# A change to a kernel

A Trainium2 kernel in raw Bass. Each change is traced through the code before it is run; then its result is given, and at the end why.

## The kernel

This version passes the check below. Parts that the changes do not touch are left out, as marked.

~~~python
from contextlib import ExitStack
import concourse.bass as bass
from concourse import mybir
F32 = mybir.dt.float32
BF16 = mybir.dt.bfloat16
U8 = mybir.dt.uint8
U32 = mybir.dt.uint32
ALU = mybir.AluOpType
ACT = mybir.ActivationFunctionType
AX = mybir.AxisListType
B, S, C = 16, 100, 256
SC, CC = 361, 192
NH, D = 16, 16
G = C // 128
HG = NH // G
SCALE = D ** -0.5
EPS = 1e-5
KEYS = (120, 120, 121)
KSTEP = 120
HI, LO = 128, CC - 128
# ... lines 21 to 29 left out
VW = 32
E, F, TOP = 8, 1024, 2
FT = F // 128
W2A = 4
FIX = 256.0
ROUND = 1.5 * 2.0 ** 23
SEG = 64.0
LIM = 4.0 * FIX
QUAD = 4
class Shared:
    pass
def setup_phase(nc, t, sh):
    with ExitStack() as ctx:
        def sb(name, shape, dt=F32):
            return ctx.enter_context(nc.sbuf_tensor(name, shape, dt))
        def sem(name):
            return ctx.enter_context(nc.semaphore(name))
        wq_rows = sb("wq_rows", [128, G, C])
# ... lines 48 to 50 left out
        gates = sb("gates", [128, 4])
        eb1_rows = sb("eb1_rows", [E * FT, 128])
        fb1_rows = sb("fb1_rows", [FT, 128])
        stats = sb("stats0", [S, B, 6])
        ps = ctx.enter_context(nc.psum_tensor("ps_setup", [128, 4, 512], F32))
        weights_loaded = sem("weights_loaded")
        loaded = sem("small_loaded")
        x_loaded = sem("x_loaded")
        ident_made = sem("ident_made")
# ... lines 60 to 67 stand in the diff
                sp.dma_start(wq_rows[:], t["Wq"].rearrange("(g p) c -> p g c", p=128)).then_inc(weights_loaded, 16)
                sp.dma_start(wkv_rows[:], t["Wkv"].rearrange("(g p) c -> p g c", p=128))\
                    .then_inc(weights_loaded, 16)
                sp.dma_start(mask_u8[:], t["mask"]).then_inc(loaded, 16)
                sp.dma_start(gates[:, 0:2], t["g_xattn"].partition_broadcast(128)).then_inc(loaded, 16)
                sp.dma_start(gates[:, 2:4], t["g_ffn"].partition_broadcast(128)).then_inc(loaded, 16)
                sp.dma_start(eb1_rows[:], t["e_b1"].rearrange("e (f p) -> (e f) p", p=128)).then_inc(loaded, 16)
                sp.dma_start(fb1_rows[:], t["f_b1"].rearrange("(f p) -> f p", p=128)).then_inc(loaded, 16)
                for tile, w in ((sh.wk1, t["w_k"]), (sh.wv1, t["w_v"])):
                    sp.dma_start(tile[0:HI, 0, :], w[0:HI, :]).then_inc(sh.later, 16)
                    sp.dma_start(tile[0:LO, 1, :], w[HI:CC, :]).then_inc(sh.later, 16)
                sp.dma_start(sh.wk1[LO:LO + 1, 1, :], t["b_k"].unsqueeze(0)).then_inc(sh.later, 16)
                sp.dma_start(sh.wv1[LO:LO + 1, 1, :], t["b_v"].unsqueeze(0)).then_inc(sh.later, 16)
# ... lines 81 to 86 left out
            def _(pool):
# ... lines 88 to 90 left out
                for m in (sh.ident, sh.identb):
                    pool.affine_select(out=m[:], in_=m[:], compare_op=ALU.not_equal, fill=1.0, base=0,
                                       pattern=[[-1, 128]], channel_multiplier=1).then_inc(ident_made, 1)
            @block.scalar
# ... lines 95 to 109 stand in the diff
                pe.wait_ge(ident_made, 4)
                for c in range(G):
                    for o in range(G):
                        pe.transpose(ps[:, 0, (c * G + o) * 128:(c * G + o + 1) * 128],
                                     wq_rows[:, o, c * 128:(c + 1) * 128], sh.ident[:]).then_inc(turned, 1)
                for n in range(2 * G):
                    pe.transpose(ps[0:HI, 1, n * 128:(n + 1) * 128], wkv_rows[:, n, 0:HI], sh.ident[:])\
                        .then_inc(turned, 1)
                    pe.transpose(ps[0:LO, 2, n * 128:(n + 1) * 128], wkv_rows[:, n, HI:CC], sh.ident[:])\
                        .then_inc(turned, 1)
                pe.wait_ge(mask_cast, 1)
                pe.transpose(ps[0:S, 3, 0:B], mask_f[:], sh.ident[0:B, 0:B]).then_inc(turned, 1)
                pe.transpose(ps[:, 3, 64:64 + E * FT], eb1_rows[:], sh.ident[0:E * FT, 0:E * FT]).then_inc(turned, 1)
                pe.transpose(ps[:, 3, 192:192 + FT], fb1_rows[:], sh.ident[0:FT, 0:FT]).then_inc(turned, 1)
            @block.vector
            def _(dve):
                dve.memset(sh.ones[:], 1.0)
                dve.memset(sh.wk0[LO:LO + 1, 1, :], 0.0)
                dve.memset(sh.wv0[LO:LO + 1, 1, :], 0.0)
                dve.memset(sh.gelu_bias[:, 0:1], -ROUND * SEG / FIX)
                dve.memset(sh.gelu_bias[:, 1:2], -ROUND * SEG / FIX + SEG / FIX)
# ... lines 131 to 133 left out
                for b in range(B):
                    dve.wait_ge(stats_done, b + 1)
                    dve.bn_aggr(sh.mv[:, b, :], stats[:, b, :])
                dve.wait_ge(loaded, 5 * 16)
                dve.tensor_copy(mask_f[:], mask_u8[:]).then_inc(mask_cast, 1)
                dve.wait_ge(turned, 4 + 8 + 3)
                dve.tensor_copy(sh.keep[:], ps[0:S, 3, 0:B])
# ... lines 141 to 156 stand in the diff
    first_layer = layer == 0
    wq, wk, wv = (sh.wq0, sh.wk0, sh.wv0) if first_layer else (sh.wq1, sh.wk1, sh.wv1)
    with ExitStack() as ctx:
        def sb(name, shape, dt=F32):
            return ctx.enter_context(nc.sbuf_tensor(f"{name}_{layer}", shape, dt))
        def psum(name, shape):
            return ctx.enter_context(nc.psum_tensor(f"{name}_{layer}", shape, F32))
        def sem(name):
            return ctx.enter_context(nc.semaphore(f"{name}_{layer}"))
        context = sb("context", [128, 2, 3, CC])
        ctxT = sb("ctxT", [128, 2, SC])
        xn = sb("xn", [S, C])
# ... lines 169 to 184 left out
        mv_now = sb("mv_now", [S, 2])
        if not first_layer:
            oT = sb("oT", [128, G, S])
            biased = sb("biased", [S, C])
# ... lines 189 to 194 left out
        tick = sh.tick
# ... lines 196 to 222 left out
        st_made = sem("st_made")
        exp_done = sem("exp_done")
        pv_done = sem("pv_done")
        oT4_made = sem("oT4_made")
        o_turned = sem("o_turned")
# ... lines 228 to 238 stand in the diff
        ORDER = [g * HG + hh for hh in range(HG) for g in range(G)]
        def run(step, eng):
            step(0, 0, 0, True, True, False, False)
            step(1, 1, 0, True, True, True, False)
            with eng.Fori(1, B // 2 - 1) as pair:
                for par in range(2):
                    step(2 * pair + par, par, pair, True, True, True, True)
            step(B - 2, 0, B // 2 - 1, True, True, True, True)
            step(B - 1, 1, B // 2 - 1, False, True, True, True)
            step(B, 0, B // 2, False, False, True, True)
            step(B + 1, 1, B // 2, False, False, False, True)
        with nc.Block() as block:
            @block.sync
            def _(sp):
# ... lines 253 to 258 left out
                def fill_stack(n, par, half, scores_before):
                    sp.wait_ge(st_made, scores_before)
                    sp.sem_inc(tick, 1)
# ... lines 262 to 265 left out
                def parts_ready(n):
                    for part, times in ((q_cut, 4), (repeated, 3), (k2_made, 1), (k3_made, 1)):
                        sp.wait_ge(part, times * (n + 1))
                        sp.sem_inc(tick, 1)
# ... lines 270 to 275 left out
                def step(b, par, pair, project, rows, attend, finish):
                    if project and pair is not B // 2 - 1:
                        sp.wait_ge(cT_made, 2 * (b + 1))
                        sp.sem_inc(tick, 1)
                        load_context(b + 2, par)
                    if attend:
                        sp.wait_ge(m_in[1 - par], 16 * (pair + par))
                        sp.sem_inc(tick, 1)
                    if rows:
                        extra_loads(sp, par, pair)
                    if project:
                        parts_ready(b + 1)
                        for half in range(2):
                            before = EXP * (b - 1) + (half + 1) * EXP // 2 if attend else 0
                            fill_stack(b + 1, 1 - par, half, before)
                run(step, sp)
            @block.gpsimd
            def _(pool):
# ... lines 294 to 302 left out
                def step(b, par, pair, project, rows, attend, finish):
                    if project:
                        third_k(b + 1)
                run(step, pool)
            @block.scalar
            def _(act):
# ... lines 309 to 341 left out
                def step(b, par, pair, project, rows, attend, finish):
                    if rows:
                        if finish:
                            act.wait_ge(pv_done, P_BUFS + CHUNKS * (b - 1))
                        read_v(b, par)
                    if attend:
                        act.wait_ge(mT_ps, b)
                        act.activation(mT[:], a_ps[0:3 * NH, 1, :].bitcast(BF16)[:, 0:S], ACT.Copy)\
                            .then_inc(mT_made, 1)
                        act.wait_ge(mT_made, b)
                        act.dma_start(stack[1 - par][SROWS:MROWS, :, 0:S], mT[:]).then_inc(m_in[1 - par], 16)
                    if project:
                        read_turned(b + 1)
                        for half in range(2):
                            act.wait_ge(stacked[par][half], HALF * (pair + 1))
                        act.sem_inc(tick, 1)
                        first_k(b + 1)
                    for c in range(CHUNKS):
                        if attend:
                            exponentials(b - 1, c)
                        if project and c == 0:
                            second_k(b + 1)
                    if finish and not first_layer:
                        act.wait_ge(oT_ps, b - 1)
                        act.activation(oT[:].rearrange("p g s -> p (g s)"), a_ps[:, 1, 0:G * S], ACT.Copy)\
                            .then_inc(oT_made, 1)
                run(step, act)
            @block.tensor
            def _(pe):
# ... lines 371 to 383 left out
                def turn_xn(n):
                    pe.wait_ge(xn_made, n + 1)
                    for g in range(G):
                        last = pe.transpose(a_ps[:, 0, g * S:(g + 1) * S], xn[:, g * 128:(g + 1) * 128],
                                            sh.ident[0:S, 0:S])
                    last.then_inc(xnT_ps, 1)
                def turn_context_hi(n, par, pair):
                    pe.wait_ge(ctx_in[par], 32 * (pair + 1))
                    pe.sem_inc(tick, 1)
                    for kt, rows in enumerate(KEYS):
                        last = pe.transpose(a_ps[:, 1, kt * KSTEP:kt * KSTEP + rows], context[0:rows, par, kt, 0:HI],
                                            sh.ident[0:rows, 0:rows])
                    last.then_inc(cT_ps, 1)
                def turn_context_lo(n, par):
                    pe.wait_ge(xnT_made, n + 1)
                    pe.sem_inc(tick, 1)
                    for kt, rows in enumerate(KEYS):
                        last = pe.transpose(a_ps[0:LO, 0, kt * KSTEP:kt * KSTEP + rows],
# ... lines 402 to 470 left out
                def step(b, par, pair, project, rows, attend, finish):
# ... lines 472 to 551 left out
            def _(dve):
# ... lines 553 to 581 left out
                def cut_q(n, piece):
# ... lines 583 to 588 left out
                    if piece == 1:
                        dve.tensor_tensor(qrest[:], qf[:], q_slot[0], ALU.subtract).then_inc(q_cut, 1)
                    elif piece == 2:
                        dve.sem_inc(tick, 1)
                        dve.tensor_copy(q_slot[1], qrest[:]).then_inc(q_cut, 1)
                    else:
                        dve.tensor_tensor(q_slot[2], qrest[:], q_slot[1], ALU.subtract).then_inc(q_cut, 1)
                def repeat_parts(n):
# ... lines 597 to 601 left out
                    dve.sem_inc(tick, 1)
# ... lines 603 to 608 left out
                def read_sums(n):
                    dve.wait_ge(pv_done, P_BUFS + CHUNKS * (n + 1))
                    dve.wait_ge(o_turned, n)
                    dve.sem_inc(tick, 1)
                    dve.tensor_copy(oT4[:], o_ps[:, 0:CHUNKS * S]).then_inc(oT4_made, 1)
                def normalise_sums(n):
                    dve.wait_ge(o_turned, n + 1)
                    per_head = a_ps[0:S, 0, :].rearrange("p (h w) -> p h w", w=VW)
                    dve.reciprocal(rden[:], per_head[:, :, D]).then_inc(rden_made, 1)
                    dve.wait_ge(rden_made, n + 1)
                    dve.tensor_tensor(o[:].rearrange("p (g hh d) -> p hh g d", g=G, d=D),
                                      per_head[:, :, 0:D].rearrange("p (hh g) d -> p hh g d", g=G),
                                      rden[:].rearrange("p (hh g) -> p hh g", g=G).unsqueeze(3)
                                      .to_broadcast([S, HG, G, D]), ALU.mult).then_inc(o_made, 1)
                    dve.wait_ge(o_made, n + 1)
                def add_to_x(n, piece):
                    steps = 3 * n
                    if piece == 0 and not first_layer:
# ... lines 627 to 634 stand in the diff
                    elif piece == 2:
                        dve.wait_ge(x_steps, steps + 1)
                        dve.sem_inc(tick, 1)
                        dve.bn_stats(stats[:], sh.x[:, n, :]).then_inc(x_steps, 1)
                    elif piece == 3:
                        dve.wait_ge(x_steps, steps + 2)
                        dve.sem_inc(tick, 1)
# ... lines 642 to 648 stand in the diff
                        dve.wait_ge(m_steps, 4 * n)
                    h = ORDER[i]
                    dve.tensor_reduce(rowmax[:, h:h + 1], rows_ps[0:S, i % ROW_BANKS, 0:SC], AX.X, ALU.max)\
                        .then_inc(rows_free, 1)
                def cut_max(n):
                    steps = 4 * n
                    dve.wait_ge(rows_free, ROW_BANKS + NH * (n + 1))
                    dve.wait_ge(mT_ps, n)
                    dve.tensor_scalar(mparts[:, 0, :], rowmax[:], -1.0, None, ALU.mult).then_inc(m_steps, 1)
                    dve.wait_ge(m_steps, steps + 1)
                    dve.scalar_tensor_tensor(out=mrest[:], in0=rowmax[:], scalar=-1.0, in1=mparts[:, 0, :],
                                             op0=ALU.mult, op1=ALU.subtract).then_inc(m_steps, 1)
                    dve.wait_ge(m_steps, steps + 2)
                    dve.tensor_copy(mparts[:, 1, :], mrest[:]).then_inc(m_steps, 1)
                    dve.wait_ge(m_steps, steps + 3)
                    dve.tensor_tensor(mparts[:, 2, :], mrest[:], mparts[:, 1, :], ALU.subtract).then_inc(m_steps, 1)
# ... lines 665 to 670 left out
                def step(b, par, pair, project, rows, attend, finish):
# ... lines 672 to 713 left out
def normalise_all(nc, sh, ctx, block_name, xnT_all, xn4, tr_ps, mean_to=None):
# ... lines 715 to 718 left out
    if mean_to is not None:
        mean_made = ctx.enter_context(nc.semaphore(f"{block_name}_mean_made"))
        share_made = ctx.enter_context(nc.semaphore(f"{block_name}_share_made"))
        share = ctx.enter_context(nc.sbuf_tensor(f"{block_name}_share", [S, 1], F32))
# ... lines 723 to 730 left out
    def on_vector(dve):
        if mean_to is not None:
            dve.memset(share[:], 1.0 / S).then_inc(share_made, 1)
        rstd_vector(dve)
        def one(pair, bank, first):
            if not first:
                dve.wait_ge(xn_turned, pair - 1)
            for j in range(2):
                b = 2 * pair + j
                dve.tensor_scalar(xn4[:, 2 * bank + j, :], sh.x[:, b, :], sh.mv[:, b, 0:1],
                                  sh.rstd[:, bass.ds(b, 1)], ALU.subtract, ALU.mult).then_inc(xn_made, 1)
        run(one, dve)
    def on_tensor(pe):
        if mean_to is not None:
            pe.wait_ge(share_made, 1)
        def one(pair, bank, first):
# ... lines 747 to 750 left out
            for j in range(2):
                pe.wait_ge(xn_made, 2 * pair + j + 1)
                pe.sem_inc(sh.tick, 1)
                for g in range(G):
                    rows = xn4[:, 2 * bank + j, g * 128:(g + 1) * 128]
                    at = (g * 2 + j) * S
                    last = pe.transpose(tr_ps[:, bank, at:at + S], rows, sh.ident[0:S, 0:S])
                    if mean_to is not None:
                        at = PAIR + g * 2 + j
                        last = pe.matmul(tr_ps[:, bank, at:at + 1], rows, share[:], start=True, stop=True)
# ... lines 761 to 775 left out
def experts_phase(nc, t, sh, w1, w2a, w1_in):
    with ExitStack() as ctx:
        def sb(name, shape, dt=F32):
            return ctx.enter_context(nc.sbuf_tensor(name, shape, dt))
        def sem(name):
            return ctx.enter_context(nc.semaphore(name))
# ... lines 782 to 800 left out
        biased = sb("hid_biased", [128, FT, S])
        act_hid = [sb(f"act_hid{j}", [128, FT, S]) for j in range(TOP)]
        stats = sb("stats_e", [S, 6])
        mv_now = sb("mv_now_e", [S, 2])
        h_ps = ctx.enter_context(nc.psum_tensor("h_ps", [128, 2 * TOP, 512], F32))
        t_ps = ctx.enter_context(nc.psum_tensor("t_ps", [128, 2, 512], F32))
        y_ps = ctx.enter_context(nc.psum_tensor("y_ps", [128, TOP, 512], F32))
        tick = sh.tick
# ... lines 809 to 820 left out
        hid_made = sem("hid_made")
        hid_turned = sem("hid_turned")
        biased_made = sem("biased_made")
        act_made = sem("act_made")
# ... lines 825 to 831 stand in the diff
        with nc.Block() as block:
            @block.sync
            def _(sp):
                for e in range(E):
# ... lines 836 to 841 left out
            def _(pool):
# ... lines 843 to 846 left out
                with pool.Fori(1, B) as b:
                    pool.wait_ge(h_made, TOP * b)
                    pool.sem_inc(tick, 1)
                    pool.tensor_copy(xnT[:], xnT_all[:, :, b, :]).then_inc(xnT_ready, 1)
            @block.scalar
            def _(act):
                on_scalar(act)
                act.wait_ge(route, 2)
                act.activation(prob[:], logits[:], ACT.Exp, bias=top_logit[:]).then_inc(prob_made, 1)
                def copy_hidden(k, j):
                    act.wait_ge(h_made, k + 1)
                    act.activation(hid[j][:].rearrange("p (a n) -> p a n", a=2),
                                   h_ps[0:S, 2 * j:2 * j + 2, :], ACT.Copy).then_inc(hid_made, 1)
                def gelu(k, j):
                    act.wait_ge(biased_made, k + 1)
                    act.activation(act_hid[j][:], biased[:], ACT.Gelu).then_inc(act_made, 1)
# ... lines 863 to 872 left out
            def _(pe):
# ... lines 874 to 876 left out
                for g in range(G):
                    last = pe.matmul(y_ps[0:B, 0, 0:E], mean[:, g, :], gate_w[:, g, :], start=(g == 0),
# ... lines 879 to 885 left out
                def first_product(b, j, free):
# ... lines 887 to 891 left out
                    for half in range(2):
                        for g in range(G):
                            last = pe.matmul(h_ps[0:S, 2 * j + half, :], xnT[:, g, :],
# ... lines 895 to 897 left out
                def turn_hidden(k, j, free):
# ... lines 899 to 901 left out
                    for f in range(FT):
                        last = pe.transpose(t_ps[:, f // 4, (f % 4) * S:(f % 4 + 1) * S],
                                            hid[j][:, f * 128:(f + 1) * 128], sh.ident[0:S, 0:S])
                    last.then_inc(hid_turned, 1)
                def second_product(b, j, free):
# ... lines 907 to 910 left out
                    for f in range(FT):
                        w = w2a[:, f, e, :] if f < W2A else w2b[:, f - W2A, e, :]
                        last = pe.matmul(y_ps[0:S, j, 0:C], act_hid[j][:, f, :], w, start=(f == 0),
# ... lines 914 to 920 left out
                def step(b, free):
                    first_product(b, 0, True)
                    turn_hidden(2 * b - 1, 1, True)
                    second_product(b - 1, 0, free)
                    first_product(b, 1, True)
                    turn_hidden(2 * b, 0, True)
                    second_product(b - 1, 1, free)
# ... lines 928 to 934 left out
            def _(dve):
# ... lines 936 to 961 left out
                def add_bias(b, j, free):
# ... lines 963 to 966 left out
                    dve.tensor_tensor(
# ... lines 968 to 970 left out
                        ALU.add).then_inc(biased_made, 1)
                def add_output(b, j):
                    e = dve.value_load(at_row[0:1, bass.ds(TOP * b + j, 1)], min_val=0, max_val=E - 1)
                    n = 7 * b + 2 * j
                    w = weight_all[:, bass.ds(TOP * b + j, 1)]
                    xb = sh.x[:, b, :]
                    dve.wait_ge(x_steps, n)
                    dve.scalar_tensor_tensor(out=xb, in0=b2[:, e, :], scalar=w, in1=xb, op0=ALU.mult, op1=ALU.add)\
                        .then_inc(x_steps, 1)
                    dve.wait_ge(y_made, TOP * b + j + 1)
                    dve.wait_ge(x_steps, n + 1)
                    dve.scalar_tensor_tensor(out=xb, in0=y_ps[0:S, j, 0:C], scalar=w, in1=xb, op0=ALU.mult,
                                             op1=ALU.add).then_inc(x_steps, 1)
                    dve.wait_ge(x_steps, n + 2)
                    dve.sem_inc(y_read, 1)
                    if j == 1:
                        dve.sem_inc(tick, 1)
                        dve.bn_stats(stats[:], xb).then_inc(x_steps, 1)
                        dve.wait_ge(x_steps, n + 3)
                        dve.sem_inc(tick, 1)
                        dve.bn_aggr(mv_now[:], stats[:]).then_inc(x_steps, 1)
                        dve.wait_ge(x_steps, n + 4)
                        dve.tensor_scalar(sh.mv[:, b, :], mv_now[:], 1.0, None, ALU.mult).then_inc(x_steps, 1)
                add_bias(0, 0, False)
                with dve.Fori(1, B) as b:
                    add_bias(b - 1, 1, True)
                    add_output(b - 1, 0)
                    add_bias(b, 0, True)
                    add_output(b - 1, 1)
                add_bias(B - 1, 1, True)
                add_output(B - 1, 0)
                add_output(B - 1, 1)
def fixed_point_phase(nc, sh, w1, w2, b2, weights_in, out_dram):
    with ExitStack() as ctx:
        def sb(name, shape, dt=F32):
            return ctx.enter_context(nc.sbuf_tensor(name, shape, dt))
# ... lines 1007 to 1184 stand in the diff
            return scope.enter_context(nc.sbuf_tensor(name, shape, dt))
        sh = Shared()
        sh.x = sb("x", [S, B, C])
        sh.mv = sb("mv", [S, B, 2])
        sh.rstd = sb("rstd", [S, B])
        sh.keep = sb("keep", [S, B])
        sh.tg = sb("tg", [128, 4])
        sh.ident = sb("ident", [128, 128])
        sh.identb = sb("identb", [128, 128], BF16)
        sh.ones = sb("ones", [1, 128])
        sh.gelu_bias = sb("gelu_bias", [128, 2])
        sh.eb1 = sb("eb1", [128, E, FT])
        sh.fb1 = sb("fb1", [128, FT])
        sh.bq1 = sb("bq1", [128, G])
        sh.bo1 = sb("bo1", [S, C])
        sh.wq0, sh.wk0, sh.wv0 = sb("wq0", [128, G, C]), sb("wk0", [128, 2, C]), sb("wv0", [128, 2, C])
        sh.wq1, sh.wk1, sh.wv1 = sb("wq1", [128, G, C]), sb("wk1", [128, 2, C]), sb("wv1", [128, 2, C])
        sh.wo1 = sb("wo1", [128, G, C])
        sh.tick = ctx.enter_context(nc.semaphore("tick"))
        sh.later = ctx.enter_context(nc.semaphore("layer1_loaded"))
        w1_in = ctx.enter_context(nc.semaphore("expert_w_in"))
        ffn_in = ctx.enter_context(nc.semaphore("ffn_w_in"))
        setup_phase(nc, t, sh)
        with ExitStack() as experts:
            w1 = sb("expert_w1", [128, G, E, F], scope=experts)
            w2a = sb("expert_w2a", [128, W2A, E, C], scope=experts)
            def load_experts(sp, par, pair):
                half = W2A // 2
                sp.dma_start(w1[:, par, pair, :], t["e_w1"][pair, par * 128:(par + 1) * 128, :]).then_inc(w1_in, 16)
# ... lines 1214 to 1250 left out
~~~

## The check

Each version is built for the chip and then run in the instruction-level simulator with its race detector on. The run must end, and the outputs must be finite and agree with the reference within bounds. A version can fail by a data race, a semaphore race, a deadlock, NaN or inf, wrong values, a read of memory that it has not written, or a refusal by the build. The simulator fills memory that was never written with NaN and refuses most reads of bytes that still belong to an earlier tile. The race detector takes semaphore waits and drains, with what follows from them, as order. Queue order serves between TensorE's matmuls and transposes, except in the row-tile case below; on another engine it does not order a compute instruction's write after an earlier compute instruction's read, whatever the distance. It also counts as data races, when nothing orders them, two engines on one PSUM bank and 32-partition quadrant, reads included; two matmuls from different row tiles of one tiling mode into one bank and quadrant; and two Pool instructions in which different Q7 cores both read or both write the same 16 partitions, the cores being counted from each operand's start partition. A wait on an engine's compute instruction covers its earlier compute instructions. Most reads of SBUF or PSUM bytes last written under another tensor's name are refused, padding included.

## Change 1, to the kernel above

~~~diff
--- before.py
+++ after.py
@@ -60,8 +60,6 @@
         mask_cast = sem("mask_cast")
         turned = sem("turned")
         stats_done = sem("stats_done")
-        evacuated = sem("setup_evacuated")
-        gates_done = sem("gates_done")
         with nc.Block() as block:
             @block.sync
             def _(sp):
@@ -95,15 +93,14 @@
             def _(act):
                 act.dma_start(sh.x[:], t["x"].rearrange("b s c -> s b c")).then_inc(x_loaded, 16)
                 act.wait_ge(loaded, 5 * 16)
-                act.activation(sh.tg[:], gates[:], ACT.Tanh).then_inc(gates_done, 1)
+                act.activation(sh.tg[:], gates[:], ACT.Tanh)
                 act.wait_ge(turned, 4)
                 act.activation(sh.wq0[:].rearrange("p c (o n) -> p c o n", o=G),
-                               ps[:, 0, :].rearrange("p (c o n) -> p c o n", c=G, o=G), ACT.Copy)\
-                    .then_inc(evacuated, 1)
+                               ps[:, 0, :].rearrange("p (c o n) -> p c o n", c=G, o=G), ACT.Copy)
                 act.wait_ge(turned, 4 + 8)
                 for n, w in ((0, sh.wk0), (1, sh.wv0)):
-                    act.activation(w[0:HI, 0, :], ps[0:HI, 1, n * C:(n + 1) * C], ACT.Copy).then_inc(evacuated, 1)
-                    act.activation(w[0:LO, 1, :], ps[0:LO, 2, n * C:(n + 1) * C], ACT.Copy).then_inc(evacuated, 1)
+                    act.activation(w[0:HI, 0, :], ps[0:HI, 1, n * C:(n + 1) * C], ACT.Copy)
+                    act.activation(w[0:LO, 1, :], ps[0:LO, 2, n * C:(n + 1) * C], ACT.Copy)
             @block.tensor
             def _(pe):
                 pe.wait_ge(weights_loaded, 2 * 16)
@@ -141,16 +138,15 @@
                 dve.tensor_copy(sh.eb1[:].rearrange("p e f -> p (e f)"), ps[:, 3, 64:64 + E * FT])
                 dve.tensor_scalar(sh.fb1[:], ps[:, 3, 192:192 + FT], FIX, None, ALU.mult)
 def rstd_steps(nc, sh, ctx, name):
-    ready = ctx.enter_context(nc.semaphore(f"{name}_var_eps"))
+    rstd_steps_done = ctx.enter_context(nc.semaphore(f"{name}_rstd_steps"))
     rooted = ctx.enter_context(nc.semaphore(f"{name}_rooted"))
-    inverted = ctx.enter_context(nc.semaphore(f"{name}_rstd"))
     def on_vector(dve):
-        dve.tensor_scalar(sh.rstd[:], sh.mv[:, :, 1], EPS, None, ALU.add).then_inc(ready, 1)
+        dve.tensor_scalar(sh.rstd[:], sh.mv[:, :, 1], EPS, None, ALU.add).then_inc(rstd_steps_done, 1)
         dve.wait_ge(rooted, 1)
-        dve.reciprocal(sh.rstd[:], sh.rstd[:]).then_inc(inverted, 1)
-        dve.wait_ge(inverted, 1)
+        dve.reciprocal(sh.rstd[:], sh.rstd[:]).then_inc(rstd_steps_done, 1)
+        dve.wait_ge(rstd_steps_done, 2)
     def on_scalar(act):
-        act.wait_ge(ready, 1)
+        act.wait_ge(rstd_steps_done, 1)
         act.activation(sh.rstd[:], sh.rstd[:], ACT.Sqrt).then_inc(rooted, 1)
     return on_vector, on_scalar
 def attention_phase(nc, sh, ctx_dram, layer, extra_loads, extra_start):
@@ -228,11 +224,11 @@
         rden_made = sem("rden_made")
         o_made = sem("o_made")
         x_steps = sem("x_steps")
-        stats_made = sem("stats_made")
-        oT_ps = sem("oT_ps")
-        oT_made = sem("oT_made")
-        out_ps = sem("out_ps")
-        out_read = sem("out_read")
+        if not first_layer:
+            oT_ps = sem("oT_ps")
+            oT_made = sem("oT_made")
+            out_ps = sem("out_ps")
+            out_read = sem("out_read")
         rstd_vector, rstd_scalar = rstd_steps(nc, sh, ctx, f"att{layer}")
         EXP = 3 * CHUNKS
         HALF = 16 * HG // 2
@@ -627,8 +623,8 @@
                         dve.wait_ge(out_ps, n + 1)
                         dve.tensor_tensor(biased[:], a_ps[0:S, 1, 0:C], sh.bo1[:], ALU.add).then_inc(out_read, 1)
                     elif piece == 1:
-                        source, made = (o, o_made) if first_layer else (biased, out_read)
-                        dve.wait_ge(made, n + 1)
+                        source = o if first_layer else biased
+                        dve.wait_ge(o_made if first_layer else out_read, n + 1)
                         dve.scalar_tensor_tensor(out=sh.x[:, n, :], in0=source[:],
                                                  scalar=sh.tg[0:S, layer:layer + 1],
                                                  in1=sh.x[:, n, :], op0=ALU.mult, op1=ALU.add).then_inc(x_steps, 1)
@@ -642,7 +638,7 @@
                         dve.bn_aggr(mv_now[:], stats[:]).then_inc(x_steps, 1)
                     elif piece == 4:
                         dve.wait_ge(x_steps, steps + 3)
-                        dve.tensor_scalar(sh.mv[:, n, :], mv_now[:], 1.0, None, ALU.mult).then_inc(stats_made, 1)
+                        dve.tensor_scalar(sh.mv[:, n, :], mv_now[:], 1.0, None, ALU.mult)
                 def row_max(n, i):
                     dve.wait_ge(rows_made, NH * n + i + 1)
                     if i == 0:
@@ -825,7 +821,6 @@
         y_made = sem("y_made")
         y_read = sem("y_read")
         x_steps = sem("x_steps_e")
-        stats_made = sem("stats_made_e")
         on_vector, on_tensor, on_scalar, xnT_made, mean_made = normalise_all(nc, sh, ctx, "experts", xnT_all,
                                                                              xn4, t_ps, mean)
         on_partitions = "(f p) n -> p f n"
@@ -1007,178 +1002,228 @@
         def sem(name):
             return ctx.enter_context(nc.semaphore(name))
         N = QUAD * S
+        QUADS = B // QUAD
+        H_BANKS = 4
+        tick = sh.tick
         xnT_all = sb("xnT_all_f", [128, G, B, S])
         xn4 = sb("xn4_f", [S, 4, C])
-        steps = [sb(f"steps{p}", [128, N]) for p in range(2)]
-        n_in = [sb(f"n_in{p}", [128, N]) for p in range(2)]
+        steps = sb("steps", [128, N])
+        shifted = [sb(f"shifted{p}", [128, N]) for p in range(2)]
         clipped = [sb(f"clipped{p}", [128, N]) for p in range(2)]
         seg = [sb(f"seg{p}", [128, N]) for p in range(2)]
         g0 = [sb(f"g0_{p}", [128, N]) for p in range(2)]
         g1 = [sb(f"g1_{p}", [128, N]) for p in range(2)]
         back = [sb(f"back{p}", [128, N]) for p in range(2)]
+        lifted = [sb(f"lifted{p}", [128, N]) for p in range(2)]
         over = [sb(f"over{p}", [128, N]) for p in range(2)]
-        hidden = [sb(f"hidden{p}", [128, FT, N]) for p in range(2)]
+        hidden = sb("hidden", [128, QUADS, FT, N])
         b2s = sb("b2s", [S, C])
         tgs = sb("tgs", [S, 1])
+        round_bias = sb("round_bias", [128, 1])
         y = [sb(f"y{p}", [S, C]) for p in range(2)]
-        h_ps = ctx.enter_context(nc.psum_tensor("h_ps_f", [128, 2, 512], F32))
+        t_ps = ctx.enter_context(nc.psum_tensor("t_ps_f", [128, 2, 512], F32))
+        h_ps = ctx.enter_context(nc.psum_tensor("h_ps_f", [128, H_BANKS, 512], F32))
         y_ps = ctx.enter_context(nc.psum_tensor("y_ps_f", [128, 2, 512], F32))
-        t_ps = ctx.enter_context(nc.psum_tensor("t_ps_f", [128, 2, 512], F32))
         h_made = sem("h_made_f")
-        h_read = sem("h_read_f")
-        rounded = sem("rounded")
+        steps_made = sem("steps_made")
+        shifted_made = sem("shifted_made")
+        placed = sem("placed")
         gelus = sem("gelus")
-        sides = sem("sides")
-        hid_steps = sem("hid_steps")
+        over_made = sem("over_made")
+        rise_made = sem("rise_made")
+        chord = sem("chord")
+        lifted_made = sem("lifted_made")
+        hid_made = sem("hid_made_f")
         y_made = sem("y_made_f")
         y_steps = sem("y_steps")
         consts = sem("consts_f")
         stored = sem("stored")
         on_vector, on_tensor, on_scalar, xnT_made, _ = normalise_all(nc, sh, ctx, "fixed", xnT_all, xn4, t_ps)
-        QUADS = B // QUAD
         with nc.Block() as block:
             @block.sync
             def _(sp):
                 with sp.Fori(0, B) as b:
-                    sp.wait_ge(y_steps, 4 * (b + 1))
+                    sp.wait_ge(y_steps, 3 * (b + 1))
                     sp.dma_start(out_dram[b, :, :], sh.x[:, b, :]).then_inc(stored, 16)
                 sp.wait_ge(stored, 16 * B)
-            def tiles(eng, step):
-                for p in range(2):
-                    step(p, p, p, 0, 0, True)
-                for f in range(2, FT):
-                    step(f, f, f % 2, 0, 0, False)
-                with eng.Fori(1, QUADS) as q:
-                    for f in range(FT):
-                        step(FT * q + f, f, f % 2, q, None, False)
             @block.tensor
             def _(pe):
                 on_tensor(pe)
                 pe.wait_ge(weights_in, 16 * 3)
                 pe.wait_ge(xnT_made, B // 2)
-                def hidden_tile(k, f, q, first):
-                    if not first:
-                        pe.wait_ge(h_read, k - 1)
+                def hidden_tile(q, f, free):
+                    if free:
+                        pe.wait_ge(steps_made, FT * q + f - H_BANKS + 1)
                     for g in range(G):
-                        last = pe.matmul(h_ps[:, f % 2, 0:N], w1[:, g, f * 128:(f + 1) * 128],
+                        last = pe.matmul(h_ps[:, f % H_BANKS, 0:N], w1[:, g, f * 128:(f + 1) * 128],
                                          xnT_all[:, g, bass.ds(QUAD * q, QUAD), :],
                                          start=(g == 0), stop=(g == G - 1))
                     last.then_inc(h_made, 1)
-                def output_tile(b, i, p, first):
-                    if not first:
-                        pe.wait_ge(y_steps, 4 * (b - 1) - 3)
+                def output_tile(q, i, free):
+                    b = QUAD * q + i
+                    if i == 0:
+                        pe.wait_ge(hid_made, FT * (q + 1))
+                    if free:
+                        pe.wait_ge(y_steps, 3 * (b - 2) + 1)
                     for f in range(FT):
-                        last = pe.matmul(y_ps[0:S, i % 2, 0:C], hidden[p][:, f, i * S:(i + 1) * S], w2[:, f, :],
+                        last = pe.matmul(y_ps[0:S, i % 2, 0:C], hidden[:, q, f, i * S:(i + 1) * S], w2[:, f, :],
                                          start=(f == 0), stop=(f == FT - 1))
                     last.then_inc(y_made, 1)
-                def quad(q, p, first, more):
-                    for i in range(QUAD):
-                        if more:
-                            for f in (2 * i, 2 * i + 1):
-                                hidden_tile(FT * (q + 1) + f, f, q + 1, False)
-                        if i == 0:
-                            pe.wait_ge(hid_steps, 4 * FT * (q + 1))
-                        output_tile(QUAD * q + i, i, p, first and i < 2)
+                def step(q, first):
+                    for f in range(FT):
+                        hidden_tile(q, f, True)
+                        if f >= 2 and f % 2 == 0:
+                            output_tile(q - 1, f // 2 - 1, not first or f // 2 - 1 >= 2)
+                    output_tile(q - 1, QUAD - 1, True)
                 for f in range(FT):
-                    hidden_tile(f, f, 0, f < 2)
-                for q in range(QUADS):
-                    quad(q, q % 2, q == 0, q + 1 < QUADS)
+                    hidden_tile(0, f, f >= H_BANKS)
+                for q in range(1, QUADS):
+                    step(q, q == 1)
+                for i in range(QUAD):
+                    output_tile(QUADS - 1, i, True)
             @block.scalar
             def _(act):
                 on_scalar(act)
-                def fill(k, f):
-                    p = f % 2
+                act.wait_ge(consts, 3)
+                def fill(q, f, free):
+                    k = FT * q + f
                     act.wait_ge(h_made, k + 1)
-                    act.activation(steps[p][:], h_ps[:, p, 0:N], ACT.Identity, bias=sh.fb1[:, f:f + 1], scale=FIX)\
-                        .then_inc(h_read, 1)
-                def ends(k, f):
-                    p = f % 2
-                    act.wait_ge(rounded, 4 * k + 3)
+                    act.activation(steps[:], h_ps[:, f % H_BANKS, 0:N], ACT.Identity, bias=sh.fb1[:, f:f + 1],
+                                   scale=FIX).then_inc(steps_made, 1)
+                    act.wait_ge(steps_made, k + 1)
+                    if free:
+                        act.wait_ge(placed, 3 * (k - 2) + 1)
+                        act.wait_ge(over_made, k - 1)
+                    act.activation(shifted[f % 2][:], steps[:], ACT.Identity, bias=round_bias[:])\
+                        .then_inc(shifted_made, 1)
+                def ends(q, f, free):
+                    k = FT * q + f
+                    act.wait_ge(placed, 3 * k + 2)
+                    if free:
+                        act.wait_ge(chord, 2 * (k - 1))
                     for n, g in enumerate((g0, g1)):
-                        act.activation(g[p][:], seg[p][:], ACT.Gelu, bias=sh.gelu_bias[:, n:n + 1], scale=1 / FIX)\
-                            .then_inc(gelus, 1)
-                for q in range(QUADS):
+                        act.activation(g[f % 2][:], seg[f % 2][:], ACT.Gelu, bias=sh.gelu_bias[:, n:n + 1],
+                                       scale=1 / FIX).then_inc(gelus, 1)
+                def lift(k, p, free):
+                    act.wait_ge(chord, 2 * (k + 1))
+                    if free:
+                        act.wait_ge(hid_made, k - 1)
+                    act.activation(lifted[p][:], back[p][:], ACT.Identity, bias=round_bias[:], scale=FIX)\
+                        .then_inc(lifted_made, 1)
+                def step(q, first, last):
                     for f in range(FT):
-                        k = FT * q + f
-                        if k >= 2:
-                            act.wait_ge(rounded, 4 * (k - 2) + 1)
-                            act.wait_ge(hid_steps, 4 * (k - 2) + 2)
-                        fill(k, f)
-                        ends(k, f)
+                        ends(q, f, not first or f >= 2)
+                        if not first or f >= 1:
+                            lift(FT * q + f - 1, (f + 1) % 2, not first or f >= 3)
+                        if f + 1 < FT:
+                            fill(q, f + 1, not first or f >= 1)
+                        elif not last:
+                            fill(q + 1, 0, True)
+                fill(0, 0, False)
+                step(0, True, False)
+                with act.Fori(1, QUADS - 1) as q:
+                    step(q, False, False)
+                step(QUADS - 1, False, True)
+                lift(FT * QUADS - 1, 1, True)
             @block.gpsimd
             def _(pool):
-                for q in range(QUADS):
+                def sides(q, f, free):
+                    k, p = FT * q + f, f % 2
+                    pool.wait_ge(shifted_made, k + 1)
+                    if free:
+                        pool.wait_ge(hid_made, k - 1)
+                    pool.sem_inc(tick, 1)
+                    pool.tensor_scalar(over[p][:], shifted[p][:], ROUND + LIM, 0.0, ALU.subtract, ALU.max)\
+                        .then_inc(over_made, 1)
+                    pool.wait_ge(gelus, 2 * (k + 1))
+                    pool.sem_inc(tick, 1)
+                    pool.tensor_tensor(g1[p][:], g1[p][:], g0[p][:], ALU.subtract).then_inc(rise_made, 1)
+                for f in range(FT):
+                    sides(0, f, f >= 2)
+                with pool.Fori(1, QUADS) as q:
                     for f in range(FT):
-                        k, p = FT * q + f, f % 2
-                        pool.wait_ge(rounded, 4 * k + 1)
-                        if k >= 2:
-                            pool.wait_ge(hid_steps, 4 * (k - 2) + 4)
-                        pool.tensor_scalar(over[p][:], n_in[p][:], LIM, 0.0, ALU.subtract, ALU.max)\
-                            .then_inc(sides, 1)
-                        pool.wait_ge(gelus, 2 * (k + 1))
-                        pool.tensor_tensor(g1[p][:], g1[p][:], g0[p][:], ALU.subtract).then_inc(sides, 1)
+                        sides(q, f, True)
             @block.vector
             def _(dve):
                 on_vector(dve)
+                dve.memset(round_bias[:], ROUND).then_inc(consts, 1)
                 dve.wait_ge(weights_in, 16 * 3)
                 dve.tensor_scalar(b2s[:], b2[:], FIX, None, ALU.mult).then_inc(consts, 1)
                 dve.tensor_scalar(tgs[:], sh.tg[0:S, 3:4], 1 / FIX, None, ALU.mult).then_inc(consts, 1)
-                dve.wait_ge(consts, 2)
-                def place(k, f):
-                    p, n = f % 2, 4 * k
-                    dve.wait_ge(h_read, k + 1)
-                    if k >= 2:
-                        dve.wait_ge(sides, 2 * (k - 1))
-                    dve.tensor_scalar(n_in[p][:], steps[p][:], ROUND, ROUND, ALU.add, ALU.subtract)\
-                        .then_inc(rounded, 1)
-                    dve.wait_ge(rounded, n + 1)
-                    dve.tensor_scalar(clipped[p][:], n_in[p][:], LIM, -LIM, ALU.min, ALU.max).then_inc(rounded, 1)
-                    dve.wait_ge(rounded, n + 2)
-                    if k >= 2:
+                dve.wait_ge(consts, 3)
+                def clip(k, p):
+                    dve.wait_ge(shifted_made, k + 1)
+                    dve.tensor_scalar(clipped[p][:], shifted[p][:], ROUND + LIM, ROUND - LIM, ALU.min, ALU.max)\
+                        .then_inc(placed, 1)
+                def segment(k, p, free):
+                    dve.wait_ge(placed, 3 * k + 1)
+                    if free:
                         dve.wait_ge(gelus, 2 * (k - 1))
-                    dve.tensor_scalar(seg[p][:], clipped[p][:], -(SEG - 1) / 2, ROUND * SEG, ALU.add, ALU.add)\
-                        .then_inc(rounded, 1)
-                    dve.wait_ge(rounded, n + 3)
+                    dve.tensor_scalar(seg[p][:], clipped[p][:], ROUND + SEG / 2, ROUND * SEG, ALU.subtract, ALU.add)\
+                        .then_inc(placed, 1)
+                def place(k, p):
+                    dve.wait_ge(placed, 3 * k + 2)
                     dve.scalar_tensor_tensor(out=back[p][:], in0=seg[p][:], scalar=ROUND * SEG, in1=clipped[p][:],
-                                             op0=ALU.subtract, op1=ALU.subtract).then_inc(rounded, 1)
-                def interpolate(k, f, buf):
-                    p, n = f % 2, 4 * k
-                    dve.wait_ge(rounded, n + 4)
-                    dve.wait_ge(sides, 2 * (k + 1))
-                    dve.tensor_tensor(back[p][:], back[p][:], g1[p][:], ALU.mult).then_inc(hid_steps, 1)
-                    dve.wait_ge(hid_steps, n + 1)
+                                             op0=ALU.subtract, op1=ALU.subtract).then_inc(placed, 1)
+                def multiply(k, p):
+                    dve.wait_ge(placed, 3 * k + 3)
+                    dve.wait_ge(rise_made, k + 1)
+                    dve.scalar_tensor_tensor(out=back[p][:], in0=back[p][:], scalar=ROUND, in1=g1[p][:],
+                                             op0=ALU.add, op1=ALU.mult).then_inc(chord, 1)
+                def make_chord(k, p):
+                    dve.wait_ge(chord, 2 * k + 1)
                     dve.scalar_tensor_tensor(out=back[p][:], in0=back[p][:], scalar=-1 / SEG, in1=g0[p][:],
-                                             op0=ALU.mult, op1=ALU.add).then_inc(hid_steps, 1)
-                    dve.wait_ge(hid_steps, n + 2)
-                    dve.tensor_scalar(back[p][:], back[p][:], FIX, ROUND, ALU.mult, ALU.add).then_inc(hid_steps, 1)
-                    dve.wait_ge(hid_steps, n + 3)
-                    dve.scalar_tensor_tensor(out=hidden[buf][:, f, :], in0=back[p][:], scalar=ROUND, in1=over[p][:],
-                                             op0=ALU.subtract, op1=ALU.add).then_inc(hid_steps, 1)
-                def add_output(b, i):
-                    p, n = i % 2, 4 * b
-                    dve.wait_ge(y_made, b + 1)
-                    dve.tensor_tensor(y[p][:], y_ps[0:S, p, 0:C], b2s[:], ALU.add).then_inc(y_steps, 1)
-                    dve.wait_ge(y_steps, n + 1)
-                    dve.tensor_scalar(y[p][:], y[p][:], ROUND, None, ALU.add).then_inc(y_steps, 1)
-                    dve.wait_ge(y_steps, n + 2)
-                    dve.tensor_scalar(y[p][:], y[p][:], ROUND, tgs[:], ALU.subtract, ALU.mult).then_inc(y_steps, 1)
-                    dve.wait_ge(y_steps, n + 3)
-                    dve.tensor_tensor(sh.x[:, b, :], y[p][:], sh.x[:, b, :], ALU.add).then_inc(y_steps, 1)
-                for q in range(QUADS + 1):
+                                             op0=ALU.mult, op1=ALU.add).then_inc(chord, 1)
+                def finish(q, f, k, p):
+                    dve.wait_ge(lifted_made, k + 1)
+                    dve.wait_ge(over_made, k + 1)
+                    dve.scalar_tensor_tensor(out=hidden[:, q, f, :], in0=lifted[p][:], scalar=ROUND, in1=over[p][:],
+                                             op0=ALU.subtract, op1=ALU.add).then_inc(hid_made, 1)
+                def add_output(q, i, piece):
+                    b, p = QUAD * q + i, i % 2
+                    n = 3 * b
+                    if piece == 0:
+                        dve.wait_ge(y_made, b + 1)
+                        dve.tensor_tensor(y[p][:], y_ps[0:S, p, 0:C], b2s[:], ALU.add).then_inc(y_steps, 1)
+                    elif piece == 1:
+                        dve.wait_ge(y_steps, n + 1)
+                        dve.tensor_scalar(y[p][:], y[p][:], ROUND, ROUND, ALU.add, ALU.subtract).then_inc(y_steps, 1)
+                    else:
+                        dve.wait_ge(y_steps, n + 2)
+                        dve.scalar_tensor_tensor(out=sh.x[:, b, :], in0=y[p][:], scalar=tgs[:],
+                                                 in1=sh.x[:, b, :], op0=ALU.mult, op1=ALU.add).then_inc(y_steps, 1)
+                OUTPUT_AT = {3: 0, 5: 1, 6: 2, 7: 3}
+                def slot(q, f, first, placing=True, chording=True):
+                    k, p = FT * q + f, f % 2
+                    i = None if first or not placing else OUTPUT_AT.get(f)
+                    if placing:
+                        clip(k, p)
+                    if not first or f >= 2:
+                        finish(q if f >= 2 else q - 1, (f - 2) % FT, k - 2, p)
+                    if placing:
+                        segment(k, p, not first or f >= 2)
+                    if i is not None:
+                        add_output(q - 1, i, 0)
+                    if chording and (not first or f >= 1):
+                        multiply(k - 1, 1 - p)
+                    if placing:
+                        place(k, p)
+                    if i is not None:
+                        add_output(q - 1, i, 1)
+                    if chording and (not first or f >= 1):
+                        make_chord(k - 1, 1 - p)
+                    if i is not None:
+                        add_output(q - 1, i, 2)
+                for f in range(FT):
+                    slot(0, f, True)
+                with dve.Fori(1, QUADS) as q:
                     for f in range(FT):
-                        if q < QUADS:
-                            k = FT * q + f
-                            if q >= 2 and f == 0:
-                                dve.wait_ge(y_made, QUAD * (q - 1))
-                            place(k, f)
-                            if k >= 1:
-                                j = k - 1
-                                interpolate(j, j % FT, (j // FT) % 2)
-                        elif f == 0:
-                            j = FT * QUADS - 1
-                            interpolate(j, j % FT, (j // FT) % 2)
-                        if q >= 1 and f % 2 == 1:
-                            add_output(QUAD * (q - 1) + f // 2, f // 2)
+                        slot(q, f, False)
+                slot(QUADS, 0, False, placing=False)
+                slot(QUADS, 1, False, placing=False, chording=False)
+                for i in range(QUAD):
+                    for piece in range(3):
+                        add_output(QUADS - 1, i, piece)
 def flamingo_kernel(nc, t, out_dram):
     with ExitStack() as ctx:
         def sb(name, shape, dt=F32, scope=ctx):
~~~

### Trace

1. Hunks, in order.
   - Setup: `evacuated` and `gates_done` and their five-plus-one increments go.
   - `rstd_steps`: `ready` and `inverted` merge into `rstd_steps_done`.
   - Attention: `stats_made` goes; `oT_ps`, `oT_made`, `out_ps`, `out_read` exist only when `not first_layer`; `add_to_x` piece 1 chooses its semaphore in the wait; piece 4 loses its increment.
   - Experts: the unused `stats_made_e` goes.
   - Fixed point: one `steps`, new `shifted`, `lifted`, `round_bias`; `hidden` holds all four quads; `h_ps` has 4 banks; `t_ps` comes first. New semaphores and a software pipeline on PE, ACT, Pool and DVE, with DVE, Pool and ACT in `Fori`.

2. Setup. Do any readers inside the block need the removed counts? No printed line waits on either one. Lines 81-90 and 131-133 are left out. The results (`sh.tg`, `sh.wq0`, `sh.wk0`) go to later blocks, as does `sh.keep`, which never had an increment. Nothing printed depends on the removed counts.

3. `rstd_steps_done`: DVE makes it 1, then waits `rooted` 1. ACT waits 1, takes the root in place and raises `rooted`. DVE inverts, making 2, and waits 2. Can ACT's wait be met by the second increment? The reciprocal starts only after `rooted`, which follows ACT's wait. Only one engine increments, so there is no ambiguity.

4. Attention. With `stats_made` gone, is `mv_now` safe when `bn_aggr` of n+1 overwrites what piece 4 of n reads? Queue order does not cover a write after a read on DVE. `bn_aggr` of n+1 waits `x_steps` 3(n+1)+2, raised by `bn_stats` of n+1, which is later on DVE than piece 4 of n. A wait on an instruction covers earlier ones, so it closes. In layer 0 `out_read` is unassigned; the new conditional does not evaluate it there. ACT's `oT_ps` use is under `not first_layer`. The PE uses are in left-out lines.

5. Space. PSUM: `t_ps` 2 + `h_ps` 4 + `y_ps` 2 = 8 banks, exactly the eight that the Trainium skill's PSUM page gives; the experts phase also used 4+2+2. Could SBUF overflow? `hidden` goes from 25600 to 51200 bytes; the work tiles number 1+2·8 = 17 at 1600 = 27200; `xnT_all` 12800, `xn4` 4096, the rest about 3 KiB: about 98 KB. `sh` is about 34 KB and the FFN weights plausibly about 17 KB, near 150 KB against about 208 KiB. Keeping the 98304 bytes of `expert_w1` and `w2a` alive would have overflowed the old version too, so their scope is closed.

6. Operands. `round_bias` is [128,1], written by `dve.memset(...).then_inc(consts, 1)`; ACT waits `consts` 3 before its first `fill`, and all three increments are DVE's. DVE reaches them after `on_vector`, which needs only `on_scalar`, placed earlier on ACT. Pool reads only SBUF (`shifted`, `g0`, `g1`). Each STT has at most one PSUM tensor, and all operands start at partition 0.

7. Arithmetic. `shifted` = ROUND+n, n an integer. Clip to ROUND±1024, exact. `seg`: clipped−(ROUND+32) = n−32, then adding 1.5·2^29 (spacing 64) rounds to a multiple of 64. The old offset 31.5 avoided ties; now n = 64m ties. Does a tie break the result? n=64 gives 32, which rounds to 0, so s=0 and n−s=64: the chord is evaluated at its upper end and gives g0+(g1−g0), the same point. n=0 gives −32, which rounds to 0. Values agree to rounding error.
   `back` = s−(ROUND+n), exact; adding ROUND gives −(n−s); times the rise, times −1/64, plus g0: the chord. `lifted` = 256·chord+ROUND, and multiplying by a power of two is exact. `finish` subtracts ROUND and adds `over` = max(n−1024, 0). `add_output` rounds y in one instruction, then y·tgs+x. The values match the old ones.

8. PE and ACT banks. Tile k goes to bank k%4 and waits `steps_made` ≥ k−3. k=4 waits 1, the read of tile 0; k=31 waits 28, the read of tile 27. `fill` waits `h_made` k+1. No two engines meet on a bank. `output_tile(b)` waits `y_steps` 3(b−2)+1, the PSUM read of b−2: b=2 waits 1, b=15 waits 40. b=0 and 1 are free, as the flags say.

9. `steps` is single. Does `fill(k+1)` overwrite it while `shifted(k)` still reads, ACT's queue order not helping? Before `fill(k+1)` comes `ends(k)`, which waits `placed` 3k+2. `segment(k)` follows `clip(k)` (`segment` waits 3k+1), and `clip(k)` waited `shifted_made` k+1. Closed by that chain. The read after write is closed by `act.wait_ge(steps_made, k + 1)`.

10. Two-slot tiles, k against k−2:
   - `shifted`: waits `placed` 3(k−2)+1 and `over_made` k−1, both readers.
   - `clipped`: DVE itself read it in `place(k-2)`; `multiply(k-2)` in slot k−1 waits `placed` 3(k−2)+3 before `clip(k)`.
   - `seg`: `gelus` 2(k−1), plus the same `placed` wait.
   - `g0`, `g1`: `chord` 2(k−1), after `make_chord(k-2)`; Pool's rise came before `multiply(k-2)`.
   - `back`: ACT's `lift(k-2)` reads it; `finish(k-2)` in slot k waits `lifted_made` k−1 before `place(k)`.
   - `lifted`, `over`: `hid_made` k−1.
   The `free` flags begin at k=2 in each: `fill(0, f+1, f>=1)`, `ends` f≥2, `lift` f≥3 with k=f−1, `sides` f≥2.
   - `y`: piece 0 of b overwrites what piece 2 of b−2 read; piece 2 of b−1 waited `y_steps` 3(b−1)+2, past 3(b−2)+3.

11. Deadlock? Slot k on DVE: `clip(k)` needs `fill(k)`, which ACT issues after `ends(k-1)` (`segment(k-1)`) and `lift(k-2)` (`make_chord(k-2)`), both slot k−1 or earlier. `finish(k-2)` needs `lift(k-2)` and `over(k-2)`. `multiply(k-1)` needs the rise, which needs `ends(k-1)` and `over(k-1)`; the latter waits `hid_made` k−2, slot k−1. All point backward.
   Slots 0 and 1: `multiply(0)` in slot 1 has `ends(0)` before `fill(1)`. Good.

12. PE against DVE at quad 1: tiles 8, 9, 10, then `output_tile(0,0)` waits `hid_made` 8. `finish(7)` lies in slot 9, needing tiles 8 and 9 only, already issued. Slot 11 needs tile 11, issued after that output; its `add_output` needs `y_made` 1. Output 1 follows tile 12 and is read in slot 13. Output 2 follows tile 14 and waits `y_steps` 1 (slot 11). Output 3 follows tile 15 and waits 4 (slot 13); it is read in slot 15. No cycle. Quad 2's first output waits `y_steps` 7, reached in slot 14.

13. Last trips. ACT step 3: f=7 does `ends(31)` and `lift(30)`, no fill; then `lift(31)` waits `chord` 64. DVE `slot(4,0)` does `finish(30)`, `multiply(31)`, `make_chord(31)`; `slot(4,1)` does `finish(31)`, `hid_made` 32. PE then issues outputs 12 to 15; DVE drains them in order. SP ends at `y_steps` 48, `stored` 256. Pool makes 32 of each count.

14. Other races: `hidden` is never reused. The write of `sh.x` follows its normalising read through `xn_made`, PE and `y_made`. Each new semaphore has one incrementing engine, and its counts follow queue order.

15. Weighing: no fault found. The riskiest new access is the single `steps` tile, rewritten by ACT after its own read; `act.wait_ge(placed, 3 * k + 2)` in `ends` closes it through `clip`. The remaining doubt is in left-out lines that might use a removed name. The forecast is a pass.

Verdict before the run: it passes the check (chance of passing: 87 in 100).

### Result

The version passed the check.

## Why change 1 passed

A near version was refused by the build:

~~~text
AssertionError: a register-held lhsT / LDWEIGHTS address is not supported with float32 operands
  line 1054, in fixed_point_phase: @block.tensor
  line 1087, in _: step(q, False)
  line 1081, in step: output_tile(q - 1, f // 2 - 1, not first or f // 2 - 1 >= 2)
  line 1074, in output_tile: last = pe.matmul(y_ps[0:S, i % 2, 0:C], hidden[:, q, f, i * S:(i + 1) * S], w2[:, f, :],
~~~

From that version to this one (the hunks that bear on the fault; 9 others are left out):

~~~diff
--- before.py
+++ after.py
@@ -1083,7 +1078,6 @@
                 for f in range(FT):
                     hidden_tile(0, f, f >= H_BANKS)
-                step(1, True)
-                with pe.Fori(2, QUADS) as q:
-                    step(q, False)
+                for q in range(1, QUADS):
+                    step(q, q == 1)
                 for i in range(QUAD):
                     output_tile(QUADS - 1, i, True)
~~~

The riskiest line is PE's second product, where `hidden[:, q, f, i * S:(i + 1) * S]` is the stationary operand. `hidden` is now one float32 tile, `[128, QUADS, FT, N]`, so `q` enters that operand's address. The older kernel chose a buffer in Python with `hidden[p]`.

`for q in range(1, QUADS):` keeps it legal: `q` is a Python integer, so each `hidden[:, q - 1, ...]` address is a constant. The near version traced `step(1, True)` with an integer, then ran `with pe.Fori(2, QUADS) as q:`. Its `step(q, False)` made the address register-held, and the build refused exactly that `output_tile` line: "a register-held lhsT / LDWEIGHTS address is not supported with float32 operands". The rule comes from the message.

The loops that stay on DVE, Pool and ACT issue no matmul, so the rule does not reach them. The experts phase respects the same limit: Pool copies `xnT_all[:, :, b, :]` into the fixed tile `xnT`, which PE reads as `xnT[:, g, :]`.

The near version also differed in nine hunks that are not shown. The build stopped at the PE line, so whether those differences matter was not run. The run-time synchronisation of the passing version holds by its waits, such as `act.wait_ge(placed, 3 * k + 2)` before `steps` is refilled.

On a chip. No chip run of this version is shown, and a pass in the simulator leaves that open.

The trace in hindsight. The outcome was right, but its reasons miss the point that the near version broke. Step 6 checks operands without the matmul's `hidden[:, q, f, ...]`, and step 1 lists the engines in `Fori` without saying why PE is not among them. Steps 8 to 13 decided the synchronisation, and their counts recompute.

Step 6 is false in "needs only `on_scalar`": after the first trips `on_vector` also runs `dve.wait_ge(xn_turned, pair - 1)`, so it needs PE's transposes too; `on_tensor` stands first on PE, so nothing blocks.

Step 2, step 4's order of piece 4 against the next `bn_stats` and PE uses of `oT_ps`, and step 5's weight sizes and closed expert scope rested on left-out lines. The pass settles for the simulator that no removed name was needed and that the tiles fit.

To carry over. When a change folds per-iteration float32 buffers into one tile indexed by the loop variable, check whether that tile is a matmul's stationary operand and whether the tensor engine's loop is a Python range or a register loop.
